# A change to a kernel

A Trainium2 kernel in raw Bass. Each change is traced through the code before it is run; then its result is given, and at the end why.

## The inputs

From the reference program:

~~~python
kernel_name = 'mk_seq_preln_d2_jaxref_r8_9f075a'
~~~

The reference program's inputs, by name, type and shape:

~~~text
L0_attn_x: float32 [1, 1024, 512]
L0_attn_Wqkv: float32 [512, 384]
L0_attn_bqkv: float32 [384]
L0_attn_Wo: float32 [128, 512]
L0_attn_bo: float32 [512]
L0_ffn_w1: float32 [1792, 512]
L0_ffn_mean_w1: float32 [1792, 512]
L0_ffn_w2: float32 [512, 1792]
L0_ffn_mean_w2: float32 [512, 1792]
L0_ffn_w3: float32 [1792, 512]
L0_ffn_mean_w3: float32 [1792, 512]
L1_attn_q_a_w: float32 [512, 192]
L1_attn_q_a_norm_w: float32 [192]
L1_attn_q_b_w: float32 [192, 6144]
L1_attn_kv_a_w: float32 [512, 128]
L1_attn_kv_a_norm_w: float32 [64]
L1_attn_kv_b_w: float32 [64, 8192]
L1_attn_o_w: float32 [4096, 512]
L1_attn_idx_wq_w: float32 [512, 2048]
L1_attn_idx_wk_w: float32 [512, 128]
L1_attn_idx_weights_w: float32 [512, 16]
L1_ffn_lora_A: float32 [8, 16, 512]
L1_ffn_lora_B: float32 [8, 512, 16]
L1_ffn_W: float32 [512, 512]
L1_ffn_bias: float32 [512]
L1_ffn_lora_weights: float32 [8]
~~~

## The kernel

This version passes the check below. Parts that the changes do not touch are left out, as marked.

~~~python
from contextlib import ExitStack
import numpy as np
import concourse.bass as bass
from concourse import mybir
F32 = mybir.dt.float32
F32R = mybir.dt.float32r
BF16 = mybir.dt.bfloat16
I8 = mybir.dt.int8
ALU = mybir.AluOpType
ACT = mybir.ActivationFunctionType
AXX = mybir.AxisListType.X
P = 128
S = 1024
HID = 512
NT = S // P
NK = HID // P
D0 = 128
INTER = 1792
NI = INTER // P
HEADS, NOPE, ROPE, VD = 32, 128, 64, 128
QKD = NOPE + ROPE
QR, KR = 192, 64
IDXH, IDXD, TOPK = 16, 128, 128
PAIRS = HEADS // 2
LATW = QR + KR + ROPE + IDXH
LORA_N, LORA_R, LORA_SCALE = 8, 16, 2.0
EPS = 1e-5
BIG = 1.0e30
FUTURE = -3.0e38
TAKEN = -3.3e38
WCHUNKS = 2 * NI + 16
ROW_FREE = 9
RING = []
# ... lines 34 to 37 left out
TRI = [P * (t * (t + 1) // 2) for t in range(NT + 1)]
def ds(start, size):
    return bass.ds(start, size)
ATT_ORDER = [(_step[0], int(_step[1:])) for _step in
             "S0 S1 S2 T0 S3 T1 S4 T2 S5 T3 S6 O0 T4 Y0 Y1 S7 Y2 T5 Y3 T6 T7 O1 Y4 Y5 Y6 Y7".split()]
PE_ORDER = """T0 Q0 S4 T1 S5 T2 S6 Q1 T3 S7 T4 Q2 T5 S8 T6 S9 V0 T7 S10 S11 Q3 T8 T9 S12 S13 V1 T10 S14 T11 T12
    S15 V2 S16 T13 T14 S17 Y0 T15 Y1 Y2 S18 V3 Q4 Y3 Q5 S19 Y4 Y5 Y6 Y7"""
DVE_ORDER = """T0 S4 C3 S5 T1 Q0 C4 S6 T2 C5 Q1 T3 C6 T4 S7 T5 S8 Q2 C7 T6 S9 C8 V0 T7 C9 S10 S11 Q3 S12 C10 S13
    C11 T8 C12 W0 T9 V1 T10 S14 C13 T11 T12 S15 C14 W1 V2 T13 W2 C15 S16 T14 Y0 T15 S17 Y1 C16 Y2 S18 V3 Q4 Y3
    C17 W3 S19 Y4 Y5 Y6 Q5 Y7 C18"""
ACT_ORDER = """T0 T1 S4 T2 S5 T3 S6 T4 T5 Q2 S7 T6 S8 V0 T7 S9 R0 W0 T8 S10 S11 S12 T9 V1 T10 S13 W1 T11 T12 S14
    V2 T13 W2 S15 T14 S16 T15 S17 V3 W3 S18 Q5 R1 S19"""
POOL_ORDER = """S4 S5 S6 G0 S7 S8 S9 S10 S11 S12 R0 S13 S14 S15 G1 S16 R1 S17 S18 S19"""
def steps(order, pair, last):
    for step in order.split():
        kind, i = step[0], int(step[1:])
        ahead = kind in "QGR" or i >= 16
        if not (ahead and last):
            yield kind, i % 16, pair + 1 if ahead else pair
Q_BANKS = (7, 6, 7, 7, 4, 6)
Y_BANKS = (7, 1, 3, 5, 7, 1, 3, 5)
GROUPS = []
# ... lines 60 to 63 left out
NG = sum(map(len, GROUPS))
def build(nc, x_in, wqkv, bqkv, wo, bo, w1, m1, w2, m2, w3, m3, qa, qan, qb, kva, kvan, kvb, ow,
# ... lines 66 to 68 left out
    with ctx:
        def sem(name):
            return ctx.enter_context(nc.semaphore(name))
        def sbin(scope, name, shape, dt=F32):
            return scope.enter_context(nc.sbuf_tensor(name, shape, dt))
        def sb(name, shape, dt=F32):
            return sbin(ctx, name, shape, dt)
        x = sb("x", [P, NT * HID])
        xn_h = sb("xn_h", [P, NK, S], F32R)
        xn_l = sb("xn_l", [P, NK, S], F32R)
        ident = sb("ident", [P, P])
        ones = sb("ones", [P, P])
        stats = sb("stats", [P, NT * 6])
        mv = sb("mv", [P, NT, 2])
        rs_var = sb("rs_var", [P, 16])
        rs_sqrt = sb("rs_sqrt", [P, 16])
        rs_out = sb("rs_out", [P, 16])
        rs_tmp = sb("rs_tmp", [P, 16])
        row_bc = sb("row_bc", [P, HID])
        n_scope = ExitStack()
        xn_t = sbin(n_scope, "xn_t", [P, 2, HID])
        n_scope.close()
        oT = sb("oT", [P, 2, HID], F32R)
        ps = ctx.enter_context(nc.psum_tensor("ps", [P, 8, 512], F32))
        pTx_h = xn_h[:].rearrange("p k s -> p (k s)").rearrange("p (b q) -> p b q", q=512)
# ... lines 94 to 105 left out
        bv_bc = sbin(a_scope, "bv_bc", [P, D0])
        wo_h = sbin(a_scope, "wo_h", [P, HID], F32R)
        wo_l = sbin(a_scope, "wo_l", [P, HID], F32R)
        sm0 = sbin(a_scope, "sm0", [P, 4 * NT])
        wring = sbin(a_scope, "wring", [P, 3, 512])
# ... lines 111 to 159 left out
        kvb_raw = sbin(r_scope, "kvb_raw", [KR, 512])
        ow_raw = sbin(r_scope, "ow_raw", [P, 2, HID])
        qbT = sbin(r_scope, "qbT", [P, 2, QR])
        kvbT = sbin(r_scope, "kvbT", [P, 4, KR])
        pr_out = sbin(r_scope, "pr_out", [P, 256 + HID])
        pr_hl = sbin(r_scope, "pr_hl", [P, 2, 256 + HID], F32R)
        r_scope.close()
        i_scope.close()
        h_scope = ExitStack()
        wq_h = sbin(h_scope, "wq_h", [P, 2, 384], F32R)
        wq_l = sbin(h_scope, "wq_l", [P, 2, 384], F32R)
        wuvo_h = sbin(h_scope, "wuvo_h", [P, HID], F32R)
        wuvo_l = sbin(h_scope, "wuvo_l", [P, HID], F32R)
        rop = sbin(h_scope, "rop", [P, 2, 2, 512])
        qc_h = [sbin(h_scope, f"qc_h{m}", [P, 2, S], F32R) for m in range(2)]
# ... lines 175 to 185 left out
        e_scope = ExitStack()
        lA_sb = sbin(e_scope, "lA_sb", [P, HID])
        lB_sb = sbin(e_scope, "lB_sb", [P, NK, P])
        lBT = sbin(e_scope, "lBT", [P, HID])
        lc_col = sbin(e_scope, "lc_col", [P, 1])
        lc2_col = sbin(e_scope, "lc2_col", [P, 1])
        lW_sb = sbin(e_scope, "lW_sb", [P, NK, HID])
        lWT = sbin(e_scope, "lWT", [P, NK, HID])
        wfin_f = sbin(e_scope, "wfin_f", [P, NK, HID])
        wfin_h = sbin(e_scope, "wfin_h", [P, NK, HID], F32R)
        wfin_l = sbin(e_scope, "wfin_l", [P, NK, HID], F32R)
        e_scope.close()
        def sems(prefix, names):
            return [sem(prefix + n) for n in names.split()]
# ... lines 200 to 207 left out
        at_o, at_ohi, at_ot, at_y, at_x = sems("at_", "o ohi ot y x")
# ... lines 209 to 222 left out
        def meet(e, n):
            e.drain().then_inc(phase, 1)
            e.wait_ge(phase, 5 * n)
        def wait_apart(e, s, value):
            e.wait_ge(s, value)
            e.sem_inc(passed, 1)
        def f(ap):
            return ap.bitcast(F32)
        def mm3(pe, dst, lh, ll, rh, rl, start, stop):
            pe.matmul(dst, lh, rl, start=start, stop=False)
            pe.matmul(dst, ll, rh, start=False, stop=False)
            return pe.matmul(dst, lh, rh, start=False, stop=stop)
        def tile(t):
            return slice(t * P, (t + 1) * P)
        def xt(t):
            return x[:, t * HID:(t + 1) * HID]
        def two_banks(b, w=1024):
            return ps[:, b:b + 2, :].rearrange("p a n -> p (a n)")[:, 0:w]
        LATE, EARLY = (4, 5, 6, 7), (1, 2, 3)
        def index_tiles(step, late, par):
            if late:
                return step * 4, [(k, t, k % 2) for k, t in enumerate(LATE)]
            return IDXH * 4 + (step - IDXH) * 3, [(k, t, (k + par) % 2) for k, t in enumerate(EARLY)]
        def late_steps(e, work):
            with e.Fori(0, IDXH // 2 - 1) as q:
                work(2 * q, True, True, 0)
                work(2 * q + 1, True, True, 1)
            work(IDXH - 2, True, True, 0)
            work(IDXH - 1, True, False, 1)
        def early_steps(e, work):
            with e.Fori(0, IDXH // 2 - 1) as q:
                work(2 * q + IDXH, False, False, 0)
                work(2 * q + IDXH + 1, False, False, 1)
            work(2 * IDXH - 2, False, False, 0)
            work(2 * IDXH - 1, False, None, 1)
        def wt_chunk(chunk):
            m = min(chunk // NI, 2)
            return m, chunk - NI * m, 512 if m < 2 else 448
        def ring(chunk):
            slot, width = RING[chunk][0], wt_chunk(chunk)[2]
            return wring[:, slot, 0:width] if slot < 3 else row_bc[:, 0:width]
        def row(v, n, parts=P):
            return v.rearrange("(a n) -> a n", a=1).broadcast_to([parts, n])
        @block.sync
        def _(sp):
            for t in range(NT):
                sp.dma_start(xt(t), x_in[0, tile(t), :]).then_inc(ld_x, 16)
            sp.dma_start(base[2][:, 0:NK * 3 * D0].rearrange("p (k n) -> p k n", k=NK),
                         wqkv.rearrange("(k p) n -> p k n", p=P)).then_inc(ld_a, 16)
            sp.dma_start(base[2][:, 2048:2048 + HID], wo).then_inc(ld_a, 16)
            with nc.allow_non_contiguous_dma(reason="a small bias column"):
                sp.dma_start(bq_col[:], bqkv[0:2 * D0].rearrange("(a p) -> p a", p=P)).then_inc(ld_a, 16)
            sp.dma_start(bv_bc[:], row(bqkv[2 * D0:3 * D0], D0)).then_inc(ld_a, 16)
            sp.dma_start(row_bc[:], row(bo, HID)).then_inc(ld_a, 16)
            pairs = ((w1, m1), (w3, m3), (w2, m2))
            for chunk in range(WCHUNKS):
# ... lines 279 to 298 left out
            with sp.Fori(0, PAIRS) as j:
                wait_apart(sp, rp_sp, j + 1)
                for a in range(2):
                    c = slice(a * ROPE, (a + 1) * ROPE)
                    src = ds(j * 2 * QKD + (1 - a) * QKD + NOPE, ROPE)
                    sp.dma_start(rp_raw[:, 0, c], qb[0:P, src]).then_inc(rp_ld, 16)
                    sp.dma_start(rp_raw[0:QR - P, 1, c], qb[P:QR, src]).then_inc(rp_ld, 16)
                wait_apart(sp, rp_sp, j + 2)
                for m in range(2):
                    cols = ds(j * 384 + P, 256)
                    sp.dma_start(wq_d[m, 0:P, cols], xn_t[:, m, 0:256]).then_inc(rp_st, 16)
                    sp.dma_start(wq_d[m, P:QR, cols], xn_t[0:QR - P, m, 256:512]).then_inc(rp_st, 16)
# ... lines 311 to 322 left out
            def load_index(item, head, slot):
                wait_apart(sp, ix_w, item - 1)
                sp.dma_start(xn_t[:, slot, :].rearrange("p (k n) -> p k n", k=NK),
                             iwq.rearrange("(k p) n -> p k n", p=P)[:, :, ds(head * IDXD, IDXD)])\
                    .then_inc(ix_slot[slot], 16)
            def load_pair(j):
                wait_apart(sp, pr_t, 2 * j + 1)
                sp.dma_start(qb_raw[:, 0, :], qb[0:P, ds(j * 2 * QKD, 2 * QKD)]).then_inc(pr_ldq, 16)
                sp.dma_start(qb_raw[0:QR - P, 1, :], qb[P:QR, ds(j * 2 * QKD, 2 * QKD)]).then_inc(pr_ldq, 16)
                sp.dma_start(kvb_raw[:], kvb[:, ds(j * 512, 512)]).then_inc(pr_ldq, 16)
                wait_apart(sp, pr_mm, j + 1)
                sp.dma_start(ow_raw[:], ow[ds(j * 256, 256), :].rearrange("(a p) n -> p a n", p=P)).then_inc(pr_ldo, 16)
            sp.dma_start(iwq_raw[:], iwk.rearrange("(k p) n -> p k n", p=P)).then_inc(ix_ld, 16)
            sp.wait_ge(ln_lo, 3 * NT)
# ... lines 337 to 342 left out
            def store_pair(j):
                wait_apart(sp, pr_sp, j + 2)
                part = f(pr_hl[:])
                sp.dma_start(wq_d[:, 0:P, ds(j * 384, P)].rearrange("m p n -> p m n"), part[:, :, 0:P])\
                    .then_inc(pr_st, 16)
                sp.dma_start(wq_d[:, P:QR, ds(j * 384, P)].rearrange("m p n -> p m n"), part[0:QR - P, :, P:256])\
                    .then_inc(pr_st, 16)
                sp.dma_start(wuvo_d[:, ds(j * P, P), :].rearrange("m p n -> p m n"), part[:, :, 256:768])\
                    .then_inc(pr_st, 16)
            load_index(19, 2, 1)
            load_pair(1)
            def follow(b, slot):
                load_index(b + 19, b + 2, slot)
                store_pair(b - 1)
                load_pair(b + 1)
# ... lines 358 to 367 left out
            def load_wq(pair):
                for m, dst in enumerate((wq_h, wq_l)):
                    sp.dma_start(f(dst[:, 0, :]), wq_d[m, 0:P, ds(pair * 384, 384)]).then_inc(hd_ldq, 16)
                    sp.dma_start(f(dst[0:QR - P, 1, :]), wq_d[m, P:QR, ds(pair * 384, 384)]).then_inc(hd_ldq, 16)
            def load_wuvo(pair):
                for m, dst in enumerate((wuvo_h, wuvo_l)):
                    sp.dma_start(f(dst[:]), wuvo_d[m, ds(pair * P, P), :]).then_inc(hd_ldu, 16)
            load_wq(0)
            load_wuvo(0)
# ... lines 377 to 392 left out
            sp.dma_start(lW_sb[:], lW.rearrange("(k p) n -> p k n", p=P)).then_inc(ld_e, 16)
            sp.dma_start(row_bc[:], row(lbias, HID)).then_inc(ld_e, 16)
            for t in range(NT):
                sp.wait_ge(en_o, t + 1)
                sp.dma_start(out[0, tile(t), :], xt(t)).then_inc(st_out, 16)
            sp.wait_ge(st_out, 16 * NT)
        @block.gpsimd
# ... lines 400 to 435 left out
            def split_index():
                pool.tensor_copy(iwq_h[:], iwq_raw[:])
                pool.drain()
                pool.tensor_tensor(iwq_l[:], iwq_raw[:], f(iwq_h[:]), ALU.subtract).then_inc(ix_w, 1)
            def index_weights_lo(item, slot):
                wait_apart(pool, ix_wh, item)
                pool.tensor_tensor(iwq_l[:], xn_t[:, slot, :].rearrange("p (k n) -> p k n", k=NK), f(iwq_h[:]),
                                   ALU.subtract).then_inc(ix_w, 1)
            def drop_later(tiles):
                for t in tiles:
                    d = acc[:, TRI[t] - P + t * P:TRI[t] + t * P]
                    pool.affine_select(out=d, in_=d, compare_op=ALU.is_ge, fill=FUTURE, base=0,
                                       pattern=[[-1, P]], channel_multiplier=1).then_inc(ix_mask, 1)
            def split_pair(j):
                wait_apart(pool, pr_ev, j + 2)
                pool.tensor_tensor(pr_hl[:, 1, :], pr_out[:], f(pr_hl[:, 0, :]), ALU.subtract)
                pool.drain().then_inc(pr_sp, 1)
# ... lines 453 to 476 left out
            def pair_work(j, par, last, order=POOL_ORDER):
                for kind, i, p in steps(order, j, last):
                    if kind == "S":
                        w = (i % NT + 1) * P
                        wait_apart(pool, hd_rec, 16 * p + i + 1)
                        pool.tensor_scalar(pm[:, i % 4, 0:w], pm[:, i % 4, 0:w], smx[:, 32 + i:33 + i], 0.0,
                                           ALU.mult, ALU.add).then_inc(hd_p, 1)
                    elif kind == "G":
                        wait_apart(pool, hd_rm, 4 * p + 2 * i + 2)
                        pool.tensor_tensor(rop[:, i, 0, :], rop[:, i, 0, :], rop[:, i, 1, :], ALU.add)
                        pool.drain().then_inc(hd_rot, 1)
                    else:
                        c = slice(512 * i, 512 * i + 512)
                        qh, ql = qc_h[1 - par], qc_l[1 - par]
                        pool.drain()
                        wait_apart(pool, hd_qhi, 4 * p + 2 * i + 2)
                        pool.tensor_tensor(ql[KR:P, 0, c], rop[KR:P, i, 0, :], f(qh[KR:P, 0, c]), ALU.subtract)
                        pool.tensor_tensor(ql[0:KR, 1, c], rop[0:KR, i, 0, :], f(qh[0:KR, 1, c]), ALU.subtract)
                        pool.drain().then_inc(hd_qlo, 1)
# ... lines 496 to 503 left out
        def _(act):
            COPY = ACT.Copy
            def sqrt(k, n):
                act.wait_ge(rs_v, k + 1)
                act.activation(rs_sqrt[:, 0:n], rs_var[:, 0:n], ACT.Sqrt).then_inc(rs_s, 1)
            def norm_hi(l, after=None):
                for t in range(NT):
                    act.wait_ge(ln_tr, NT * l + t + 1)
                    act.activation(xn_h[:, :, tile(t)], ps[:, t % 2, :].rearrange("p (k s) -> p k s", k=NK),
                                   COPY).then_inc(ln_hi, 1)
                    if after and t >= 1:
                        after()
            chunks = list(range(WCHUNKS))
            def weight_chunk():
                if not chunks:
                    return
                chunk = chunks.pop(0)
                m, s, width = wt_chunk(chunk)
                slot = ring(chunk)
                act.wait_ge(wt_d, chunk + 1)
                act.activation(sgn[m][:, s * width:(s + 1) * width], slot, ACT.Sign)
                act.drain()
                act.activation(slot, slot, ACT.Abs, accum_out=absum[:, chunk:chunk + 1])
                act.drain().then_inc(wt_abs, 1)
# ... lines 528 to 567 left out
            def weight_hi(g, par, k):
                act.wait_ge(ff_tr, 3 * g + k + 1)
                act.activation(wc_h[:, par, k, :], ps[:, 6 + (3 * par + k) % 2, :], COPY).then_inc(ff_hi, 1)
            with act.Fori(0, 2) as half:
                for k in range(3):
                    weight_hi(half * NI, 0, k)
                def step(s, par, last=False):
                    g = half * NI + s
                    if not last:
                        weight_hi(g + 1, 1 - par, 0)
                        weight_hi(g + 1, 1 - par, 1)
                    act.wait_ge(ff_gate, g + 1)
                    act.wait_ge(ff_mul, g + 1)
                    act.activation(silu[:], ps[:, 4, :], ACT.Silu).then_inc(ff_silu, 1)
                    act.wait_ge(ff_mul, g + 2)
                    act.activation(hT_h[:, par, :], hf[:], COPY).then_inc(ff_hhi, 1)
                    if not last:
                        weight_hi(g + 1, 1 - par, 2)
# ... lines 586 to 607 left out
            def index_hi(step, par):
                act.wait_ge(ix_q, step + 3)
                act.activation(iqT_h[:, par, :], ps[:, par, :], COPY).then_inc(ix_qhi, 1)
            def index_weights_hi(item, slot, loads):
                act.wait_ge(ix_slot[slot], 16 * loads)
                wait_apart(act, ix_q, item + 1)
                wait_apart(act, ix_w, item)
                act.activation(iwq_h[:], xn_t[:, slot, :].rearrange("p (k n) -> p k n", k=NK), COPY)\
                    .then_inc(ix_wh, 1)
            def index_relu(step, late, par):
                base_tile, tiles = index_tiles(step, late, par)
                for k, t, slot in tiles:
                    w = (t + 1) * P
                    act.wait_ge(ix_s, base_tile + k + 1)
                    act.wait_ge(ix_acc, base_tile + k)
                    act.activation(relu[:, slot, 0:w], two_banks(2 + 2 * slot, w), ACT.Relu).then_inc(ix_r, 1)
            def late_work(step, late, late_next, par):
                index_hi(step + 1, 1 - par)
                index_weights_hi(step + 3, 1 - par, (step - par) // 2 + 2)
                index_relu(step, late, par)
# ... lines 628 to 654 left out
            def pair_work(j, par, last, order=ACT_ORDER):
                for kind, i, p in steps(order, j, last):
                    if kind == "S":
                        w = (i % NT + 1) * P
                        act.wait_ge(hd_max, 16 * p + i + 1)
                        act.activation(pm[:, i % 4, 0:w], pm[:, i % 4, 0:w], ACT.Exp, bias=smx[:, i:i + 1],
                                       scale=-1.0, accum_out=smx[:, 16 + i:17 + i])
                        act.drain().then_inc(hd_exp, 1)
                    elif kind == "T":
                        t = i % NT
                        dst = pTa_h[:] if t < 4 else pTx_h
                        for c, g in GROUPS[i]:
                            nk = min(4, t + 1 - 4 * c)
                            act.wait_ge(hd_tr, NG * p + g + 1)
                            act.activation(dst[:, 4 * c:4 * c + nk, tile(t % 4)],
                                           ps[:, 4 + g % 2, 0:nk * P].rearrange("p (k s) -> p k s", k=nk),
                                           COPY).then_inc(hd_hi, 1)
                    elif kind == "V":
                        h, b = divmod(i, 2)
                        mine, other = slice(KR * h, KR * h + KR), slice(KR * (1 - h), KR * (1 - h) + KR)
                        act.wait_ge(hd_o, 4 * p + i + 1)
                        act.activation(ol_half[mine, :], ps[other, 6, :], COPY).then_inc(hd_ocp, 1)
                    elif kind == "W":
                        h, b = divmod(i, 2)
                        mine = slice(KR * h, KR * h + KR)
                        act.wait_ge(hd_of, 4 * p + i + 2)
                        act.activation(ol_h[mine, 512 * b:512 * b + 512], ol_f[mine, :], COPY).then_inc(hd_ohi, 1)
                    elif kind == "Q":
                        n, bank = i // 3, Q_BANKS[i]
                        c = slice(512 * n, 512 * n + 512)
                        act.wait_ge(hd_q, 6 * p + i + 1)
                        act.activation(qc_h[1 - par][0:KR, 0, c], ps[0:KR, bank, :], COPY)
                        act.activation(qc_h[1 - par][KR:P, 1, c], ps[KR:P, bank, :], COPY).then_inc(hd_qhi, 1)
                    else:
                        c = slice(512 * i, 512 * i + 512)
                        act.wait_ge(hd_rot, 2 * p + i + 1)
                        act.activation(qc_h[1 - par][KR:P, 0, c], rop[KR:P, i, 0, :], COPY)
                        act.activation(qc_h[1 - par][0:KR, 1, c], rop[0:KR, i, 0, :], COPY).then_inc(hd_qhi, 1)
            pair_work(-1, 1, False, "Q2 R0 Q5 R1 S16 S17 S18 S19")
            with act.Fori(0, PAIRS // 2 - 1) as q:
                pair_work(2 * q, 0, False)
                pair_work(2 * q + 1, 1, False)
            pair_work(PAIRS - 2, 0, False)
            pair_work(PAIRS - 1, 1, True)
            meet(act, 4)
            sqrt(4, NT)
            norm_hi(3)
            act.wait_ge(en_tb, 1)
            act.wait_ge(en_c, 1)
            act.activation(lBT[:], ps[:, 0, :], ACT.Identity, scale=lc2_col[:]).then_inc(en_bt, 1)
            for k in range(NK):
                act.wait_ge(en_tw, k + 1)
                act.activation(lWT[:, k, :], ps[:, 1 + k, :], COPY).then_inc(en_wt, 1)
        @block.vector
        def _(dve):
            dve.drain().then_inc(ff_lo, 2)
            dve.drain().then_inc(ff_mul, 1)
            dve.drain().then_inc(ff_x, 1)
            dve.drain().then_inc(ix_acc, 1)
            dve.drain().then_inc(hd_lo, 2)
            dve.drain().then_inc(hd_of, 1)
            dve.drain().then_inc(hd_x, NT)
            def rsqrt(k, n):
                v, r, q = rs_var[:, 0:n], rs_out[:, 0:n], rs_tmp[:, 0:n]
                dve.drain().then_inc(rs_v, 1)
                dve.wait_ge(rs_s, k + 1)
                dve.reciprocal(r, rs_sqrt[:, 0:n])
                dve.drain()
                dve.tensor_tensor(q, r, r, ALU.mult)
                dve.drain()
                dve.tensor_tensor(q, q, v, ALU.mult)
                dve.drain()
                dve.tensor_scalar(q, q, -0.5, 1.5, ALU.mult, ALU.add)
                dve.drain()
                dve.tensor_tensor(r, r, q, ALU.mult)
                dve.drain()
            def split(hi, lo, src):
                dve.tensor_copy(hi, src)
                dve.drain()
                return dve.tensor_tensor(lo, src, f(hi), ALU.subtract)
            def norm(l, k):
                for t in range(NT):
                    if l == 0:
                        dve.wait_ge(ld_x, 16 * NT)
                    dve.bn_stats(stats[:, 6 * t:6 * t + 6], xt(t))
                dve.drain()
                for t in range(NT):
                    dve.bn_aggr(mv[:, t, :], stats[:, 6 * t:6 * t + 6])
                dve.drain()
                dve.tensor_scalar(rs_var[:, 0:NT], mv[:, :, 1], EPS, None, ALU.add)
                rsqrt(k, NT)
                def lo(t):
                    dve.wait_ge(ln_hi, NT * l + t + 1)
                    dve.tensor_tensor(xn_l[:, :, tile(t)], ps[:, t % 2, :].rearrange("p (k s) -> p k s", k=NK),
                                      f(xn_h[:, :, tile(t)]), ALU.subtract).then_inc(ln_lo, 1)
                for t in range(NT):
                    if t >= 2:
                        dve.wait_ge(ln_tr, NT * l + t - 1)
                    dve.tensor_scalar(xn_t[:, t % 2, :], xt(t), mv[:, t, 0:1], rs_out[:, t:t + 1],
                                      ALU.subtract, ALU.mult).then_inc(ln_xn, 1)
                    if t >= 1:
                        lo(t - 1)
                lo(NT - 1)
                dve.drain()
            norm(0, 0)
            dve.wait_ge(ld_a, 80)
            raw = base[2][:, 0:NK * 3 * D0].rearrange("p (k n) -> p k n", k=NK)
            split(wqkv_h[:], wqkv_l[:], raw)
            split(wo_h[:], wo_l[:], base[2][:, 2048:2048 + HID])
            dve.drain().then_inc(at_w, 1)
            for t in range(NT):
                dve.tensor_tensor(xt(t), xt(t), row_bc[:], ALU.add)
            dve.drain().then_inc(row_free, 1)
            for u in range(4):
                m, n = divmod(u, 2)
                c = slice(512 * n, 512 * n + 512)
                dve.wait_ge(at_q, u + 1)
                split(qkT_h[:, m, c], qkT_l[:, m, c], xn_t[:, u % 2, :])
                dve.drain().then_inc(at_qkv, 1)
            for b in range(2):
                dve.wait_ge(at_proj, 5 + b)
                tmp = xn_t[:, b, :].rearrange("p (k s) -> p k s", k=4)
                for i in range(4):
                    dve.tensor_tensor(tmp[:, i, :], ps[:, 4 + b, tile(i)], bv_bc[:], ALU.add)
                dve.drain()
                split(v_h[:, 4 * b:4 * b + 4, :], v_l[:, 4 * b:4 * b + 4, :], tmp)
                dve.drain().then_inc(at_v, 1)
            for kind, i in ATT_ORDER:
                if kind == "S":
                    dve.wait_ge(at_s, i + 1)
                    dve.tensor_reduce(sm0[:, i:i + 1], two_banks(2 * (i % 2)), AXX, ALU.max)
                    dve.drain()
                    dve.tensor_scalar(sm0[:, NT + i:NT + i + 1], sm0[:, i:i + 1], -float(D0) ** -0.5, None, ALU.mult)\
                        .then_inc(at_max, 1)
                elif kind == "T":
                    for c in range(2):
                        dve.wait_ge(at_hi, 2 * i + c + 1)
                        dst = (slice(None), slice(4 * c, 4 * c + 4), tile(i % 4))
                        dve.tensor_tensor(pTx_l[dst], ps[:, 4 + c, :].rearrange("p (k s) -> p k s", k=4),
                                          f(pTx_h[dst]), ALU.subtract).then_inc(at_lo, 1)
                elif kind == "O":
                    dve.wait_ge(at_ohi, i + 1)
                    dve.tensor_tensor(oT[:, 1, :], ps[:, 6, :], f(oT[:, 0, :]), ALU.subtract).then_inc(at_ot, 1)
                    dve.reciprocal(sm0[:, 3 * NT + 4 * i:3 * NT + 4 * i + 4], sm0[:, 2 * NT + 4 * i:2 * NT + 4 * i + 4])
                    dve.drain()
                else:
                    dve.wait_ge(at_y, i + 1)
                    dve.scalar_tensor_tensor(xt(i), ps[:, 7 - i % 2, :], sm0[:, 3 * NT + i:3 * NT + i + 1], xt(i),
                                             ALU.mult, ALU.add).then_inc(at_x, 1)
            dve.drain()
            norm(1, 1)
            dve.wait_ge(wt_tot, 2)
            for m, (a, b) in enumerate(((0, NI), (NI, 2 * NI), (2 * NI, WCHUNKS))):
                dve.tensor_reduce(coef[:, m:m + 1], ps[:, 7, a:b], AXX, ALU.add)
            dve.drain()
            dve.tensor_scalar(coef[:], coef[:], 1.0 / (INTER * HID), None, ALU.mult)
            meet(dve, 1)
            def effective(s, k):
                dst = weff[:, k, :]
                if k < 2:
                    sg, bs = sgn[k][:, ds(s * 512, 512)], base[k][:, ds(s * 512, 512)]
                else:
                    sg, bs = (a[:].rearrange("p (c n) -> p c n", c=NK)[:, :, ds(s * P, P)]
                              for a in (sgn[2], base[2]))
                    dst = dst.rearrange("p (c n) -> p c n", c=NK)
                dve.scalar_tensor_tensor(dst, sg, coef[:, k:k + 1], bs, ALU.mult, ALU.add).then_inc(ff_we, 1)
            def weight_lo(g, par, k):
                dve.wait_ge(ff_hi, 3 * g + k + 1)
                dve.tensor_tensor(wc_l[:, par, k, :], ps[:, 6 + (3 * par + k) % 2, :], f(wc_h[:, par, k, :]),
                                  ALU.subtract).then_inc(ff_lo, 1)
            with dve.Fori(0, 2) as half:
                for k in range(3):
                    effective(0, k)
                for k in range(3):
                    weight_lo(half * NI, 0, k)
                    effective(1, k)
                def step(s, par, ahead=True, last=False):
                    g = half * NI + s
                    for k in range(0 if last else 2):
                        weight_lo(g + 1, 1 - par, k)
                        if ahead:
                            effective(s + 2, k)
                    dve.wait_ge(ff_silu, g + 1)
                    dve.wait_ge(ff_up, g + 1)
                    dve.tensor_tensor(hf[:], ps[:, 5, :], silu[:], ALU.mult).then_inc(ff_mul, 1)
                    dve.drain()
                    dve.wait_ge(ff_hhi, g + 1)
                    dve.tensor_tensor(hT_l[:, par, :], hf[:], f(hT_h[:, par, :]), ALU.subtract).then_inc(ff_h, 1)
                    dve.drain()
                    if not last:
                        weight_lo(g + 1, 1 - par, 2)
                        if ahead:
                            effective(s + 2, 2)
                with dve.Fori(0, (NI - 2) // 2) as q:
                    step(2 * q, 0)
                    step(2 * q + 1, 1)
                step(NI - 2, 0, ahead=False)
                step(NI - 1, 1, last=True)
                for i in range(4):
                    xs = x[:, ds((half * 4 + i) * HID, HID)]
                    dve.wait_ge(ff_y, 4 * half + i + 1)
                    dve.tensor_tensor(xs, xs, ps[:, i, :], ALU.add).then_inc(ff_x, 1)
                dve.drain()
            meet(dve, 2)
            norm(2, 2)
            dve.memset(f(latT_h[QR - P:P, 1, :]), 0.0)
            dve.memset(f(latT_l[QR - P:P, 1, :]), 0.0)
            dve.memset(acc[:], 0.0)
            dve.wait_ge(ld_l, 16 * 18)
            split(wlat_h[:], wlat_l[:], wlat_raw[:])
            dve.drain().then_inc(lt_w, 1)
            dve.wait_ge(lt_ev, NT)
            for c, (a, w) in enumerate(((0, QR), (QR, KR))):
                sq = lat_sq[:, :, 0:w]
                dve.tensor_tensor(sq, lat[:, :, a:a + w], lat[:, :, a:a + w], ALU.mult)
                dve.drain()
                dve.tensor_reduce(rs_var[:, NT * c:NT * c + NT], sq, AXX, ALU.add)
                dve.drain()
                dve.tensor_scalar(rs_var[:, NT * c:NT * c + NT], rs_var[:, NT * c:NT * c + NT], 1.0 / w, EPS,
                                  ALU.mult, ALU.add)
                dve.drain()
            rsqrt(3, 16)
            for t in range(NT):
                for c, (a, w) in enumerate(((0, QR), (QR, KR))):
                    dve.scalar_tensor_tensor(latn[:, t, a:a + w], lat[:, t, a:a + w],
                                             rs_out[:, NT * c + t:NT * c + t + 1], norm_bc[:, a:a + w],
                                             ALU.mult, ALU.mult)
            kp = lat[:, :, QR + KR:QR + KR + ROPE].rearrange("p t (i two) -> p t i two", two=2)
            ko = latn[:, :, QR + KR:QR + KR + ROPE].rearrange("p t (i two) -> p t i two", two=2)
            for o in range(2):
                own, partner = kp[:, :, :, o], kp[:, :, :, 1 - o]
                dve.tensor_tensor(rope_t[:, 0], own, cosk[:], ALU.mult)
                dve.tensor_tensor(rope_t[:, 1], partner, sink[:], ALU.mult)
                dve.drain()
                dve.tensor_tensor(ko[:, :, :, o], rope_t[:, 0], rope_t[:, 1], ALU.add if o else ALU.subtract)
                dve.drain()
            lv = latn[:, :, QR:QR + KR]
            dve.tensor_copy(latn[:, :, QR + KR + ROPE:384], lv)
            dve.tensor_copy(v3[:, :, 0:KR], lv)
            dve.tensor_copy(v3[:, :, 2 * KR:3 * KR], lv)
            dve.drain()
            dve.tensor_tensor(v3[:, :, KR:2 * KR], lv, f(v3[:, :, 0:KR]), ALU.subtract)
            dve.tensor_scalar(iw[:], lat[:, :, QR + KR + ROPE:LATW], float(IDXH) ** -0.5 * float(IDXD) ** -0.5, None,
                              ALU.mult)
            dve.drain().then_inc(lt_norm, 1)
            for t in range(NT):
                dve.wait_ge(lt_hi, t + 1)
                src = ps[:, 4 + t % 2, :]
                dve.tensor_tensor(latT_l[:, 0, tile(t)], src[:, 0:P], f(latT_h[:, 0, tile(t)]), ALU.subtract)
                dve.tensor_tensor(latT_l[0:QR - P, 1, tile(t)], ps[0:QR - P, 4 + t % 2, P:2 * P],
                                  f(latT_h[0:QR - P, 1, tile(t)]), ALU.subtract)
                dve.tensor_tensor(latT_l[:, 2:4, tile(t)], src[:, 2 * P:4 * P].rearrange("p (k s) -> p k s", k=2),
                                  f(latT_h[:, 2:4, tile(t)]), ALU.subtract)
                dve.drain().then_inc(lt_lo, 1)
            for b in range(2):
                c = slice(512 * b, 512 * b + 512)
                dve.wait_ge(ix_qhi, b + 1)
                dve.tensor_tensor(ikT_l[:, c], ps[:, b, :], f(ikT_h[:, c]), ALU.subtract).then_inc(ix_qlo, 1)
            def index_lo(step, par):
                dve.wait_ge(ix_qhi, step + 3)
                dve.tensor_tensor(iqT_l[:, par, :], ps[:, par, :], f(iqT_h[:, par, :]), ALU.subtract)\
                    .then_inc(ix_qlo, 1)
            def index_work(step, late, late_next, par):
                if late_next is not None:
                    index_lo(step + 1, 1 - par)
                base_tile, tiles = index_tiles(step, late, par)
                for k, t, slot in tiles:
                    w = (t + 1) * P
                    at = acc[:, TRI[t] - P:TRI[t] - P + w]
                    dve.wait_ge(ix_r, base_tile + k + 2)
                    head = step if late else step - IDXH
                    dve.scalar_tensor_tensor(at, relu[:, slot, 0:w], iw[:, t, ds(head, 1)], at, ALU.mult, ALU.add)\
                        .then_inc(ix_acc, 1)
                dve.drain()
            def topk_round(tiles):
                for k, t in enumerate(tiles):
                    dve.max(top8[:, k, :], acc[:, TRI[t] - P:TRI[t + 1] - P])
                dve.drain()
                for k, t in enumerate(tiles):
                    at = acc[:, TRI[t] - P:TRI[t + 1] - P]
                    dve.match_replace(at, top8[:, k, :], at, TAKEN)
                dve.drain()
            def topk_mask(tiles):
                for t in tiles:
                    dve.tensor_scalar(mbias[:, TRI[t]:TRI[t + 1]], acc[:, TRI[t] - P:TRI[t + 1] - P],
                                      TAKEN, BIG, ALU.not_equal, ALU.mult)
            def early_work(step, late, late_next, par):
                index_work(step, late, late_next, par)
                topk_round(LATE)
            index_lo(0, 0)
            late_steps(dve, index_work)
            dve.wait_ge(ix_mask, 1 + len(LATE))
            early_steps(dve, early_work)
            topk_mask(LATE)
            dve.wait_ge(ix_mask, NT)
            with dve.Fori(0, TOPK // 32):
                for _ in range(4):
                    topk_round(EARLY)
            topk_mask(EARLY)
            meet(dve, 3)
            def reciprocal(count, i):
                dve.wait_ge(hd_exp, count)
                dve.reciprocal(smx[:, 32 + i:33 + i], smx[:, 16 + i:17 + i]).then_inc(hd_rec, 1)
            def pair_work(j, par, last, order=DVE_ORDER):
                for kind, i, p in steps(order, j, last):
                    if kind == "S":
                        t = i % NT
                        w = (t + 1) * P
                        if i >= 4:
                            dve.wait_ge(hd_tr, NG * p + GROUPS[i - 4][-1][1] + 1)
                        wait_apart(dve, hd_s, 16 * p + i + 1)
                        dve.tensor_tensor_reduce(out=pm[:, i % 4, 0:w], in0=two_banks(2 * (i % 2), w),
                                                 in1=mbias[:, TRI[t]:TRI[t + 1]], scale=1.0, scalar=3.0 * BIG,
                                                 op0=ALU.add, op1=ALU.min, accum_out=smx[:, i:i + 1])
                        dve.drain().then_inc(hd_max, 1)
                    elif kind == "C":
                        reciprocal(16 * p + i + 1, i)
                    elif kind == "T":
                        t = i % NT
                        dh, dl = (pTa_h[:], pTa_l[:]) if t < 4 else (pTx_h, pTx_l)
                        for c, g in GROUPS[i]:
                            nk = min(4, t + 1 - 4 * c)
                            at = (slice(None), slice(4 * c, 4 * c + nk), tile(t % 4))
                            dve.wait_ge(hd_hi, NG * p + g + 1)
                            dve.tensor_tensor(dl[at], ps[:, 4 + g % 2, 0:nk * P].rearrange("p (k s) -> p k s", k=nk),
                                              f(dh[at]), ALU.subtract).then_inc(hd_lo, 1)
                    elif kind == "V":
                        h, b = divmod(i, 2)
                        r, c = slice(KR * h, KR * h + KR), slice(512 * b, 512 * b + 512)
                        dve.wait_ge(hd_ocp, 4 * p + i + 1)
                        dve.tensor_tensor(ol_f[r, :], ps[r, 6, :], ol_half[r, :], ALU.add)
                        dve.drain().then_inc(hd_of, 1)
                    elif kind == "W":
                        h, b = divmod(i, 2)
                        r, c = slice(KR * h, KR * h + KR), slice(512 * b, 512 * b + 512)
                        dve.wait_ge(hd_ohi, 4 * p + i + 1)
                        dve.tensor_tensor(ol_l[r, c], ol_f[r, :], f(ol_h[r, c]), ALU.subtract).then_inc(hd_olo, 1)
                        dve.drain()
                    elif kind == "Q":
                        (n, piece), bank = divmod(i, 3), Q_BANKS[i]
                        c = slice(512 * n, 512 * n + 512)
                        if piece < 2:
                            dve.wait_ge(hd_q, 6 * p + i + 1)
                            dve.tensor_tensor(rop[:, n, piece, :], ps[:, bank, :], (cosq, sinq)[piece][:, c], ALU.mult)\
                                .then_inc(hd_rm, 1)
                        else:
                            qh, ql = qc_h[1 - par], qc_l[1 - par]
                            dve.wait_ge(hd_qhi, 4 * p + (1 if n == 0 else 3))
                            dve.tensor_tensor(ql[0:KR, 0, c], ps[0:KR, bank, :], f(qh[0:KR, 0, c]), ALU.subtract)
                            dve.tensor_tensor(ql[KR:P, 1, c], ps[KR:P, bank, :], f(qh[KR:P, 1, c]), ALU.subtract)\
                                .then_inc(hd_qalo, 1)
                    else:
                        dve.wait_ge(hd_y, NT * p + i + 2)
                        dve.tensor_tensor(xt(i), xt(i), ps[:, Y_BANKS[i], :], ALU.add).then_inc(hd_x, 1)
                dve.drain()
            pair_work(-1, 1, False, "Q0 Q1 Q2 Q3 Q4 Q5 S16 S17 C16 S18 C17 S19 C18")
            with dve.Fori(0, PAIRS // 2 - 1) as q:
                pair_work(2 * q, 0, False)
                pair_work(2 * q + 1, 1, False)
            pair_work(PAIRS - 2, 0, False)
            pair_work(PAIRS - 1, 1, True)
            meet(dve, 4)
            norm(3, 4)
            dve.wait_ge(ld_e, 16 * (3 + NK + LORA_N))
            dve.tensor_scalar(lc2_col[:], lc_col[:], LORA_SCALE, None, ALU.mult).then_inc(en_c, 1)
            for t in range(NT):
                dve.tensor_tensor(xt(t), xt(t), row_bc[:], ALU.add)
            for k in range(NK):
                dve.wait_ge(en_wt, k + 1)
                dve.wait_ge(en_mm, k + 1)
                dve.tensor_tensor(wfin_f[:, k, :], ps[:, (5, 6, 7, 0)[k], :], lWT[:, k, :], ALU.add)
                dve.drain()
                split(wfin_h[:, k, :], wfin_l[:, k, :], wfin_f[:, k, :])
                dve.drain().then_inc(en_w, 1)
            for t in range(NT):
                dve.wait_ge(en_y, t + 1)
                dve.tensor_tensor(xt(t), xt(t), ps[:, 1 + t % 2, :], ALU.add).then_inc(en_o, 1)
        @block.tensor
        def _(pe):
            pe.drain().then_inc(ix_r, 1)
            pe.drain().then_inc(pr_t, 1)
            pe.drain().then_inc(pr_mm, 1)
            pe.drain().then_inc(pr_st, 1)
            pe.drain().then_inc(pr_ev, 1)
            pe.drain().then_inc(pr_sp, 1)
            pe.drain().then_inc(hd_y, 1)
            pe.wait_ge(consts, 1)
            def norm_tr(l):
                for t in range(NT):
                    pe.wait_ge(ln_xn, NT * l + t + 1)
                    if t >= 2:
                        pe.wait_ge(ln_lo, NT * l + t - 1)
                    for k in range(NK):
                        last = pe.transpose(ps[:, t % 2, tile(k)], xn_t[:, t % 2, tile(k)], ident[:])
                    last.then_inc(ln_tr, 1)
                pe.wait_ge(ln_lo, NT * l + NT)
            norm_tr(0)
            pe.wait_ge(at_w, 1)
            for u in range(4):
                m, n = divmod(u, 2)
                c = slice(512 * n, 512 * n + 512)
                for k in range(NK):
                    last = mm3(pe, ps[:, u, :], wqkv_h[:, k, tile(m)], wqkv_l[:, k, tile(m)],
                               xn_h[:, k, c], xn_l[:, k, c], k == 0, k == NK - 1)
                last.then_inc(at_proj, 1)
            for t in range(NT):
                for k in range(NK):
                    last = mm3(pe, ps[:, 4 + t // 4, tile(t % 4)], xn_h[:, k, tile(t)], xn_l[:, k, tile(t)],
                               wqkv_h[:, k, tile(2)], wqkv_l[:, k, tile(2)], k == 0, k == NK - 1)
                if t % 4 == 3:
                    last.then_inc(at_proj, 1)
            pe.wait_ge(at_qkv, 4)
            for kind, i in ATT_ORDER:
                if kind == "S":
                    if i >= 2:
                        pe.wait_ge(at_exp, i - 1)
                    for n in range(2):
                        c = slice(512 * n, 512 * n + 512)
                        last = mm3(pe, ps[:, 2 * (i % 2) + n, :], qkT_h[:, 0, tile(i)], qkT_l[:, 0, tile(i)],
                                   qkT_h[:, 1, c], qkT_l[:, 1, c], True, True)
                    last.then_inc(at_s, 1)
                elif kind == "T":
                    pe.wait_ge(at_exp, i + 1)
                    for c in range(2):
                        if i == 0:
                            pe.wait_ge(at_v, c + 1)
                        else:
                            pe.wait_ge(at_lo, 2 * i + c - 1)
                        for k in range(4):
                            last = pe.transpose(ps[:, 4 + c, tile(k)], p0[:, i % 3, tile(4 * c + k)], ident[:])
                        last.then_inc(at_tr, 1)
                elif kind == "O":
                    pe.wait_ge(at_lo, 8 * (i + 1))
                    if i:
                        pe.wait_ge(at_ot, i)
                        pe.wait_ge(at_x, 4)
                    for k in range(NT):
                        last = mm3(pe, ps[:, 6, :], v_h[:, k, :], v_l[:, k, :], pTx_h[:, k, :], pTx_l[:, k, :],
                                   k == 0, k == NT - 1)
                    last.then_inc(at_o, 1)
                else:
                    pe.wait_ge(at_ot, i // 4 + 1)
                    if i >= 2:
# ... lines 1098 to 1103 left out
            meet(pe, 1)
            with pe.Fori(0, 2) as half:
                tokens = ds(half * 512, 512)
                def transposes(g, par, k):
                    pe.wait_ge(ff_we, 3 * g + k + 1)
                    pe.wait_ge(ff_lo, 3 * g + k + 1)
                    for c in range(NK):
                        last = pe.transpose(ps[:, 6 + (3 * par + k) % 2, tile(c)], weff[:, k, tile(c)], ident[:])
                    last.then_inc(ff_tr, 1)
                def project(g, par, k, done):
                    pe.wait_ge(ff_lo, 3 * g + k + 3)
                    for c in range(NK):
                        last = mm3(pe, ps[:, 4 + k, :], wc_h[:, par, k, tile(c)], wc_l[:, par, k, tile(c)],
                                   xn_h[:, c, tokens], xn_l[:, c, tokens], c == 0, c == NK - 1)
                    last.then_inc(done, 1)
                def down(g, par, first=False, last=False):
                    pe.wait_ge(ff_h, g + 1)
                    pe.wait_ge(ff_lo, 3 * g + 5)
                    for i in range(4):
                        one = mm3(pe, ps[:, i, :], hT_h[:, par, tile(i)], hT_l[:, par, tile(i)],
                                  wc_h[:, par, 2, :], wc_l[:, par, 2, :], first, last)
                        if last:
                            one.then_inc(ff_y, 1)
                def step(s, par, before="run", last=False):
                    g = half * NI + s
                    if not last:
                        transposes(g + 1, 1 - par, 0)
# ... lines 1131 to 1139 left out
                for k in range(3):
                    transposes(half * NI, 0, k)
                step(0, 0, before="")
                pe.wait_ge(ff_x, 4 * half + 1)
                step(1, 1, before="first")
                with pe.Fori(2, NI - 2, 2) as s:
# ... lines 1146 to 1148 left out
                step(NI - 1, 1, last=True)
                down(half * NI + NI - 1, 1, last=True)
            meet(pe, 2)
            norm_tr(2)
# ... lines 1153 to 1167 left out
            def index_project(step, late, par):
                pe.wait_ge(ix_w, step + 2)
                pe.wait_ge(ix_qlo, step + 1)
                c = slice(512, 1024) if late else slice(0, 512)
                for k in range(NK):
                    last = mm3(pe, ps[:, par, :], iwq_h[:, k, :], iwq_l[:, k, :], xn_h[:, k, c], xn_l[:, k, c],
                               k == 0, k == NK - 1)
                last.then_inc(ix_q, 1)
# ... lines 1176 to 1185 left out
            def index_scores(step, late, par):
                base_tile, tiles = index_tiles(step, late, par)
                pe.wait_ge(ix_qlo, step + 3)
                for k, t, slot in tiles:
                    w = (t + 1) * P
                    pe.wait_ge(ix_r, base_tile + k)
                    for b in range(1 if t < 4 else 2):
                        c = slice(512 * b, min(w, 512 * b + 512))
                        last = mm3(pe, ps[:, 2 + 2 * slot + b, 0:c.stop - c.start], iqT_h[:, par, tile(t % 4)],
                                   iqT_l[:, par, tile(t % 4)], ikT_h[:, c], ikT_l[:, c], True, True)
                    last.then_inc(ix_s, 1)
            def late_work(step, late, late_next, par):
                index_project(step + 1, late_next, 1 - par)
                index_scores(step, late, par)
# ... lines 1200 to 1229 left out
            def pair_work(j, par, last, order=PE_ORDER):
                for kind, i, p in steps(order, j, last):
# ... lines 1232 to 1259 left out
                    elif kind == "V":
# ... lines 1261 to 1264 left out
                        pe.wait_ge(hd_of, 4 * p + i + 1)
                        if i == 0 and not last:
                            pe.wait_ge(hd_rm, 4 * p + 6)
                        elif i == 0:
# ... lines 1269 to 1299 left out
                    elif kind == "Y":
                        pe.wait_ge(hd_olo, 4 * p + (3 if i < 4 else 4))
                        pe.wait_ge(hd_ldu, 32 * p + 32)
                        if i == 0 and not last:
                            pe.wait_ge(hd_rm, 4 * p + 7)
                        elif i in (1, 2):
# ... lines 1306 to 1340 left out
_INS = ['L0_attn_x', 'L0_attn_Wqkv', 'L0_attn_bqkv', 'L0_attn_Wo', 'L0_attn_bo', 'L0_ffn_w1', 'L0_ffn_mean_w1',
# ... lines 1342 to 1345 left out
def rope_tables():
    inv = (np.float32(1.0) / np.float32(10000.0) ** (np.arange(0, ROPE, 2, dtype=np.float32) / np.float32(ROPE)))
    ang = np.arange(S, dtype=np.float32)[:, None] * inv.astype(np.float32)[None, :]
    cos, sin = np.cos(ang).astype(np.float32), np.sin(ang).astype(np.float32)
    sign = np.where(np.arange(ROPE) % 2 == 0, -1.0, 1.0).astype(np.float32)
    scale = np.float32(-float(QKD) ** -0.5)
    cos_q = np.tile(np.repeat(cos, 2, axis=1).T, (2, 1)) * scale
    sin_q = np.tile((np.repeat(sin, 2, axis=1) * sign).T, (2, 1)) * scale
    cos_k, sin_k = (np.ascontiguousarray(a.reshape(NT, P, ROPE // 2).transpose(1, 0, 2)) for a in (cos, sin))
    return {"cos_q": np.ascontiguousarray(cos_q), "sin_q": np.ascontiguousarray(sin_q), "cos_k": cos_k, "sin_k": sin_k}
def kernel(**inputs):
# ... lines 1357 to 1360 left out
    for name, a in [(n, inputs[n]) for n in _INS] + list(rope_tables().items()):
        a = np.ascontiguousarray(a)
        arrays[f"in_{name}"] = a
        args.append(nc.dram_tensor(f"in_{name}", a.shape, F32, kind="ExternalInput").ap())
    args.append(nc.dram_tensor("out", (1, S, HID), F32, kind="ExternalOutput").ap())
    for name, shape in (("wq", (2, QR, PAIRS * 384)), ("wuvo", (2, PAIRS * P, HID))):
        args.append(nc.dram_tensor(name, shape, F32).ap())
# ... lines 1368 to 1370 left out
~~~

## The check

Each version is built for the chip and then run in the instruction-level simulator with its race detector on. The run must end, and the outputs must be finite and agree with the reference within bounds. A version can fail by a data race, a semaphore race, a deadlock, NaN or inf, wrong values, a read of memory that it has not written, or a refusal by the build. The simulator fills memory that was never written with NaN and refuses most reads of bytes that still belong to an earlier tile. The race detector takes semaphore waits and drains, with what follows from them, as order. Queue order serves between TensorE's matmuls and transposes, except in the row-tile case below; on another engine it does not order a compute instruction's write after an earlier compute instruction's read, whatever the distance. It also counts as data races, when nothing orders them, two engines on one PSUM bank and 32-partition quadrant, reads included; two matmuls from different row tiles of one tiling mode into one bank and quadrant; and two Pool instructions in which different Q7 cores both read or both write the same 16 partitions, the cores being counted from each operand's start partition. A wait on an engine's compute instruction covers its earlier compute instructions. Most reads of SBUF or PSUM bytes last written under another tensor's name are refused, padding included.

## Change 1, to the kernel above

~~~diff
--- before.py
+++ after.py
@@ -733,10 +733,10 @@
                 dve.drain()
                 return dve.tensor_tensor(lo, src, f(hi), ALU.subtract)
             def norm(l, k):
-                for t in range(NT):
-                    if l == 0:
+                if l == 0:
+                    for t in range(NT):
                         dve.wait_ge(ld_x, 16 * NT)
-                    dve.bn_stats(stats[:, 6 * t:6 * t + 6], xt(t))
+                        dve.bn_stats(stats[:, 6 * t:6 * t + 6], xt(t))
                 dve.drain()
                 for t in range(NT):
                     dve.bn_aggr(mv[:, t, :], stats[:, 6 * t:6 * t + 6])
@@ -801,7 +801,10 @@
                     dve.wait_ge(at_y, i + 1)
                     dve.scalar_tensor_tensor(xt(i), ps[:, 7 - i % 2, :], sm0[:, 3 * NT + i:3 * NT + i + 1], xt(i),
                                              ALU.mult, ALU.add).then_inc(at_x, 1)
+                    if i >= 1:
+                        dve.bn_stats(stats[:, 6 * i - 6:6 * i], xt(i - 1))
             dve.drain()
+            dve.bn_stats(stats[:, 6 * NT - 6:6 * NT], xt(NT - 1))
             norm(1, 1)
             dve.wait_ge(wt_tot, 2)
             for m, (a, b) in enumerate(((0, NI), (NI, 2 * NI), (2 * NI, WCHUNKS))):
@@ -855,6 +858,8 @@
                     dve.wait_ge(ff_y, 4 * half + i + 1)
                     dve.tensor_tensor(xs, xs, ps[:, i, :], ALU.add).then_inc(ff_x, 1)
                 dve.drain()
+                for i in range(4):
+                    dve.bn_stats(stats[:, ds((half * 4 + i) * 6, 6)], x[:, ds((half * 4 + i) * HID, HID)])
             meet(dve, 2)
             norm(2, 2)
             dve.memset(f(latT_h[QR - P:P, 1, :]), 0.0)
@@ -1006,6 +1011,8 @@
                     else:
                         dve.wait_ge(hd_y, NT * p + i + 2)
                         dve.tensor_tensor(xt(i), xt(i), ps[:, Y_BANKS[i], :], ALU.add).then_inc(hd_x, 1)
+                        if last and i >= 4:
+                            dve.bn_stats(stats[:, 6 * (i - 4):6 * (i - 3)], xt(i - 4))
                 dve.drain()
             pair_work(-1, 1, False, "Q0 Q1 Q2 Q3 Q4 Q5 S16 S17 C16 S18 C17 S19 C18")
             with dve.Fori(0, PAIRS // 2 - 1) as q:
@@ -1014,6 +1021,8 @@
             pair_work(PAIRS - 2, 0, False)
             pair_work(PAIRS - 1, 1, True)
             meet(dve, 4)
+            for t in range(4, NT):
+                dve.bn_stats(stats[:, 6 * t:6 * t + 6], xt(t))
             norm(3, 4)
             dve.wait_ge(ld_e, 16 * (3 + NK + LORA_N))
             dve.tensor_scalar(lc2_col[:], lc_col[:], LORA_SCALE, None, ALU.mult).then_inc(en_c, 1)
~~~

### Trace

1. Hunks in order.
 (a) `norm`: the eight `bn_stats` into `stats` now run only for `l == 0`.
 (b) Attention Y step on VectorE: after the `scalar_tensor_tensor` on `xt(i)`, `bn_stats` of `xt(i - 1)` into `stats[6i-6:6i]`. After the closing drain comes tile 7, into `stats[42:48]`.
 (c) FFN half loop: after the drain, four `bn_stats` with `ds` offsets on `stats` and `x`.
 (d) `pair_work` Y step: when `last and i >= 4`, `bn_stats` of `xt(i - 4)` into `stats[6(i-4):6(i-3)]`.
 (e) After `meet(dve, 4)`: `bn_stats` of tiles 4..7. No semaphore, PSUM bank or allocation changes.

2. Coverage of `stats` is counted first, since `norm` no longer fills it. norm(0) fills tiles 0..7 itself. For norm(1), Y1..Y7 fill tiles 0..6 and the line after the drain fills 7. For norm(2), half 0 fills tiles 0..3 at offsets 0, 6, 12, 18, and half 1 fills tiles 4..7 at 24, 30, 36, 42. For norm(3), Y4..Y7 of the last pair fill 0..3 and the loop after the meet fills 4..7. Every norm gets all eight tiles, with the same 6-column width, so no stale statistic is aggregated.

3. Are the values final when the statistics are taken? In attention, `xt(i)` receives its bias through `row_bc` before the loop, and the Y step is the single further addition. The next writer is the FFN. In the FFN, tile `half*4+i` is written once, by `xs + ps`, so after half 0 tiles 0..3 are final. In the heads, each pair adds to every tile. The guard `last` restricts the new read to pair 15, the last addition to that tile. Other callers pass `last` False, and the preamble order has no Y. The values match what `norm` would have read.

4. norm(0): `if l == 0` encloses the loop, with the wait `ld_x` at 128 still ahead of the first read. The removed branch for l > 0 held no wait, so none goes with it. The first `dve.drain()` in `norm` remains and orders every `bn_stats` before `bn_aggr`, the tile 7 one included.

5. Writes of `stats` after earlier reads: queue order does not serve here on VectorE. norm(0)'s `bn_aggr` reads are followed by `dve.drain()`, long before Y1. norm(1)'s reads are drained before the FFN, norm(2)'s before the heads. Only VectorE touches `stats`. Within each group the 6-column slices are disjoint.

6. Writes of x after the new reads. The attention reads are drained by the post-loop drain or by the one in norm(1), and the FFN additions come after. The reads in half 0 touch tiles 0..3, while half 1 writes tiles 4..7. `meet(dve, 2)` drains before the heads write any tile. The reads after `meet(dve, 4)` are drained inside norm(3) before `xt(t) + row_bc`. All of these close on drains.

7. Reads of x after its writes, FFN: `dve.drain()` stands between the last addition and the first `bn_stats`. In (e), `meet` drains. For tile 7 in (b), the drain is directly above it.

8. Last pair, with steps Q and those numbered 16 and above dropped: the order near the end is V3, Y3, W3, Y4, Y5, Y6, Y7. Kind W ends in `dve.drain()`. So the additions on tiles 0..3 are all drained before Y4 reads `xt(0)`, and likewise for Y5..Y7. This holds without the unseen TensorE lines.

9. Attention, the hard place. The order is Y0 Y1 S7 Y2 T5 Y3 T6 T7 O1 Y4 Y5 Y6 Y7. Y2 reads `xt(1)` after S7, whose branch has a drain. Y4 reads `xt(3)` after O1, which ends in a drain. Y1 reads `xt(0)` with only the write of `xt(1)` between, and no drain. Y3 reads `xt(2)` with T5's two subtractions and the write of `xt(3)` between. Y5, Y6 and Y7 read tiles 4, 5 and 6 with one addition each between.

10. Does a semaphore close those? Y1 waits `at_y` at 2. The printed TensorE wait is `at_ot` at `i // 4 + 1`, raised by O0 before Y0's addition. The lines after `if i >= 2:` are left out. Banks 7 and 6 alternate, so a wait there would plausibly cover tile i-2, not i-1. For Y1 there is none. The order of the write of `xt(0)` and its read rests on the VectorE queue alone.

11. Is this a read after a write that the queue covers? The Trainium skill's VectorE page calls a same-engine read directly behind its write unsafe, with about 32 stale columns at the tail, and says one intervening VectorE operation removes the staleness. Here each such read has at least one full 512-column addition between it and the write. The check denies queue order explicitly to a write after an earlier read, whatever the distance. These are reads after writes, and not adjacent ones. Tile 7 has the drain as well. A detector that accepts only drains and waits for this direction would instead flag Y1. The statement of the check leaves that possible, so this is the main risk.

12. Other engines on x: during the attention Y steps no printed engine writes `xt`, since the `x_in` loads ended before `ld_x` at 128. At the end, output DMAs wait on `en_o`. The FFN x reads race with nothing printed.

13. Legality and progress: `bn_stats` takes 512 SBUF columns of fp32 into 6 columns, the same form as before. The `ds` offsets `(half*4+i)*6` stay within 48, and those on x are the form used two lines above. The increments `at_x`, `ff_x` and `hd_x` remain on the additions, ahead of the new reads, so no waiter is starved. WAW on `stats` between phases is separated by drains.

14. Weighing: coverage, final values, overwrites and progress all close. The riskiest new access is Y1's `bn_stats` of `xt(0)` behind Y0's addition. What closes it is the intervening `scalar_tensor_tensor` on `xt(1)`, under the VectorE one-operation rule, rather than a drain or semaphore. The forecast is a pass, with a data race at that spot as the clear alternative.

Verdict before the run: it passes the check (chance of passing: 60 in 100).

### Result

The version failed with a data race.

~~~text
RaceCondition: Single-core race (core 0)
READ(x) without proper synchronization with prior op WRITE(x) which is DVE instruction #97, but this READ is only synchronized with DVE instructions through #94.
Prior Instruction I-2995 : DVE TensorScalarPtr wait:S[at_y]>=1 out=[dt.float32@x_set:[[4096, 128], [1, 512]]] in=[dt.float32@ps_set+3584:[[4096, 128], [1, 512]], dt.float32@sm0_set+24:[[32, 128], [1, 1]], dt.float32@x_set:[[4096, 128], [1, 512]]] op0=AluOpType.mult reverse0=False op1=AluOpType.add reverse1=False apply_transpose=False is_tensor_scalar_addr=False is_scalar_tensor_tensor=True is_tensor_tensor_scan=False negate_second_output=False  update:S[at_x]++1
Current Instruction I-2998 : DVE BNStats out=[dt.float32@stats_set:[[48, 128], [1, 6]]] in=[dt.float32@x_set:[[4096, 128], [1, 512]]] 
~~~

## Trying a fix

Steps 9 to 11 found it, step 11 as the alternative: the `x` write, DVE instruction #97 (I-2995), is Y0's addition on `xt(0)`; I-2998 is Y1's `bn_stats`, synchronized only through #94. A drain before this read also serves Y3, Y5, Y6 and Y7.

~~~diff
--- before.py
+++ after.py
@@ -803,4 +803,5 @@
                                              ALU.mult, ALU.add).then_inc(at_x, 1)
                     if i >= 1:
+                        dve.drain()
                         dve.bn_stats(stats[:, 6 * i - 6:6 * i], xt(i - 1))
             dve.drain()
~~~

Each attention `bn_stats` now follows a drain that covers the addition on `xt(i - 1)`. The drain waits on no other engine and changes no semaphore count, so no deadlock is added. The FFN reads, the tile 7 read and those after `meet(dve, 4)` already have drains, and W3 drains between Y3 and Y4 in the last pair. What remains is a fault the first one hid, most likely in the last pair or the FFN `ds` slices; that weighs little. Chance of passing: 94 in 100.

The patched version passed the check.

The run confirms that a drain ahead of the attention `bn_stats` satisfies the check; the patched version was not run on a chip. It orders each read after the write, so it cures the fault and keeps the moved statistics. It also waits for the addition on `xt(i)`, which this read does not need; a drain ahead of that addition would also cover `xt(i - 1)`. At Y2 and Y4 the drains of S7 and O1 already served.

## Why change 1 failed

The rule that decides comes from the check and the message: on VectorE a read after a write needs a drain or a semaphore wait between them, even when another instruction intervenes. In the passing kernel the loop's closing `dve.drain()` stood before norm(1) read x.

The Trainium skill's VectorE page reports, for the cases it measured, that one intervening VectorE operation removes the staleness, and Y1's addition intervenes. That evidence suggests that a chip may read the right values here. The page also says that AWS's compiler treats a same-engine read after a write as needing a semaphore, so the measurement is not a guarantee. The failing version was not run on a chip.

The trace in hindsight. Steps 9 and 10 found the exact pair: "The order of the write of `xt(0)` and its read rests on the VectorE queue alone." Step 11 then cleared it, because "These are reads after writes, and not adjacent ones", and step 14 chose a pass. That took a chip measurement for the detector's rule. The check counts "semaphore waits and drains, with what follows from them, as order", and grants queue order only between TensorE instructions; its remark about a write after a read grants nothing for the other direction. The printed code also drains before dependent VectorE reads, as in `split` and `rsqrt`, and Y1 had no such drain.

The drain accounting in step 8 holds. `xt(0)` to `xt(3)` are drained by W3 before Y4, and `meet(dve, 4)` drains tiles 4 to 7. The head statistics were therefore already ordered, and the patched version passed with them untouched. The same undrained shape stood at Y3, Y5, Y6 and Y7 of attention; those were likely to be flagged too, and the patched version drains them as well. That is inferred: the message names only Y1's read, and the TensorE lines after `if i >= 2:` are left out.

To carry over. When a VectorE read is moved up behind a VectorE write of the same bytes, find between the two a drain, or a semaphore wait that covers the write. An unrelated instruction between them may spare the chip, by the skill page's measurement, but does not satisfy this race detector.
